# A change to a kernel

A Trainium2 kernel in raw Bass. Each change is traced through the code before it is run; then its result is given, and at the end why.

## The inputs

The reference program's inputs, by name, type and shape:

~~~text
x: float32 [3125, 256]
src: int32 [50000]
dst: int32 [50000]
edge_attr_16: float32 [50000, 16]
edge_attr_3: float32 [50000, 3]
edge_attr_4: float32 [50000, 4]
L0_gnn_W_up0: float32 [64, 64]
L0_gnn_W_up1: float32 [64, 64]
L0_gnn_M1: float32 [16, 64]
L0_gnn_M2: float32 [64, 64]
L0_gnn_M3: float32 [64, 64]
L0_gnn_M4: float32 [64, 256]
L0_gnn_W_lin0: float32 [64, 64]
L0_gnn_W_lin1: float32 [64, 64]
L0_gnn_Wsc0: float32 [64, 64]
L0_gnn_Wsc1: float32 [64, 64]
L0_gnn_Wc0: float32 [64, 5]
L0_gnn_Wc1: float32 [64, 4]
L0_gnn_WB0: float32 [64, 64]
L0_gnn_WB1: float32 [64, 64]
L0_gnn_gamma0: float32 [64]
L0_gnn_beta0: float32 [64]
L0_gnn_gamma1: float32 [64]
L0_ffn_Wr: float32 [256, 8]
L0_ffn_br: float32 [8]
L0_ffn_W1: float32 [8, 256, 256]
L0_ffn_b1: float32 [8, 256]
L0_ffn_g1: float32 [8, 256]
L0_ffn_be1: float32 [8, 256]
L0_ffn_m1: float32 [8, 256]
L0_ffn_v1: float32 [8, 256]
L0_ffn_W2: float32 [8, 256, 256]
L0_ffn_b2: float32 [8, 256]
L0_ffn_g2: float32 [8, 256]
L0_ffn_be2: float32 [8, 256]
L0_ffn_m2: float32 [8, 256]
L0_ffn_v2: float32 [8, 256]
L0_ffn_Wo: float32 [8, 256, 256]
L0_ffn_bo: float32 [8, 256]
L1_gnn_lin_src_w0: float32 [64, 64]
L1_gnn_lin_src_w1: float32 [64, 64]
L1_gnn_lin_dst_w0: float32 [64, 64]
L1_gnn_lin_dst_w1: float32 [64, 64]
L1_gnn_tp1_w00: float32 [64, 64]
L1_gnn_tp1_w11: float32 [64, 64]
L1_gnn_tp1_w01: float32 [64, 64]
L1_gnn_tp1_w10: float32 [64, 64]
L1_gnn_tp2_w00: float32 [64, 64]
L1_gnn_tp2_w11: float32 [64, 64]
L1_gnn_tp2_w01: float32 [64, 64]
L1_gnn_tp2_w10: float32 [64, 64]
L1_gnn_lin_hidden_w0: float32 [64, 64]
L1_gnn_lin_hidden_w1: float32 [64, 64]
L1_gnn_lin_scalar_w: float32 [64, 64]
L1_ffn_Wg: float32 [256, 8]
L1_ffn_bg: float32 [8]
L1_ffn_bias: float32 [8]
L1_ffn_W1: float32 [8, 256, 512]
L1_ffn_b1: float32 [8, 512]
L1_ffn_W2: float32 [8, 512, 256]
L1_ffn_b2: float32 [8, 256]
~~~

## The kernel

This version passes the check below. Parts that the changes do not touch are left out, as marked.

~~~python
from contextlib import ExitStack
import numpy as np
import concourse.bass as bass
from concourse import mybir
F32 = mybir.dt.float32
I32 = mybir.dt.int32
U32 = mybir.dt.uint32
ALU = mybir.AluOpType
ACT = mybir.ActivationFunctionType
AX = mybir.AxisListType.X
N, D, C, E = 3125, 256, 64, 50000
P = 125
NT = N // P
CT = 5
CHUNKS = NT // CT
CN = CT * P
ET = E // P
GT = 4
# ... lines 19 to 21 left out
R, HID = 16, 64
UNROLL = 4
PASSES = (G - 4) // UNROLL
ACC_ROWS = 26 * 128
T2 = 448
NEXP = 8
H1 = 256
H2 = 512
SPLIT = (0, 375, 625)
LN_EPS, BN_EPS = 1e-5, 1e-3
# ... lines 32 to 37 stand in the diff
class Buffers:
    pass
def bc(ap, n, axis):
    v = ap.unsqueeze(axis)
    shape = list(v.shape)
    shape[axis] = n
    return v.broadcast_to(shape)
def linker(eng, sem):
    def link(ins):
        ins.then_inc(sem, 1)
        eng.wait_ge(sem, 1)
        eng.sem_inc(sem, -1)
    return link
def tell(eng, ins, own, *sems):
    ins.then_inc(own, 1)
    eng.wait_ge(own, 1)
    eng.sem_inc(own, -1)
    for s in sems:
        eng.sem_inc(s, 1)
class Signals:
    SHARED = {"dve_step", "act_step", "variance", "deviation", "h_ready", "turned", "hT_ready", "h_free",
              "gates_in_psum", "logits_ready", "exps_ready", "gates_ready", "gates_turned", "gates_T_ready",
              "bias_in_psum", "hidden_in_psum", "hidden_ready", "out_in_psum", "out_added"}
    def __init__(self, nc, ctx):
        self.nc, self.ctx, self.shared = nc, ctx, {}
    def get(self, phase, name):
        if name not in self.SHARED:
            return self.ctx.enter_context(self.nc.semaphore(f"{phase}_{name}"))
# ... lines 66 to 71 stand in the diff
    def sem(name):
        return S.signals.get("su", name)
    S.x = sb("x_nodes", [P, NT, D])
    S.ident = sb("ident", [128, 128])
    S.ones = sb("ones", [P, 128])
    S.src = sb("src_idx", [P, ET], I32)
    S.dst = sb("dst_idx", [P, ET], I32)
    S.dstf = sb("dst_float", [P, ET])
    S.put = sb("scatter_idx", [P, ET], I32)
    S.sh0 = sb("edge_sh", [P, ET, 4])
    S.shn = sb("edge_unit", [P, ET, 3])
    S.q = sb("edge_q", [P, ET])
    S.wh = sb("w_hidden", [128, C])
    S.wm = sb("w_main", [128, D])
    S.lsc = sb("w_scalar", [C, C])
# ... lines 87 to 92 stand in the diff
             for l in range(2)]
# ... lines 94 to 117 stand in the diff
            def _(act):
                act.wait_ge(s_nrm, 1)
                act.sem_inc(s_nrm, -1)
                nc.scalar.activation(nrm[:, :], nrm[:, :], ACT.Sqrt).then_inc(s_root, 1)
            @block.sync
# ... lines 123 to 135 stand in the diff
                link(nc.gpsimd.memset(S.ident[:, :], 0.0))
                link(nc.gpsimd.affine_select(out=S.ident[:, :], in_=S.ident[:, :], compare_op=ALU.not_equal, fill=1.0,
                                             base=0, pattern=[[-1, 128]], channel_multiplier=1))
                link(nc.gpsimd.memset(S.before[:, :], 1.0))
                link(nc.gpsimd.affine_select(out=S.before[:, :], in_=S.before[:, :], compare_op=ALU.is_gt, fill=0.0,
                                             base=0, pattern=[[-1, P]], channel_multiplier=1))
                nc.gpsimd.iota(dumpi[:, :], pattern=[[0, 1]], base=N, channel_multiplier=1).then_inc(s_iota, 1)
# ... lines 143 to 149 stand in the diff
                link(nc.vector.memset(WR[:, :, :], 0.0))
                dve.wait_ge(s_iota, 1)
                nc.vector.tensor_copy(S.dump[:, :], dumpi[:, :])
                dve.wait_ge(s_load, 16 * len(loads))
# ... lines 154 to 162 left out
                link(nc.vector.tensor_tensor(S.shn[:, :, :], ev[:, :, :], bc(nrm[:, :], 3, 2), ALU.mult))
# ... lines 164 to 167 left out
                for i, f in enumerate((k / SQ3, k, k, k)):
# ... lines 169 to 181 left out
                for h in range(2):
                    rows = slice(C * h, C * (h + 1))
                    nc.vector.tensor_scalar(S.wd[rows, 1, rows], pz[4][rows, 0:C], INV_TP, None, ALU.mult)
# ... lines 185 to 188 left out
            def _(pe):
                pe.wait_ge(s_load, 16 * len(loads))
# ... lines 191 to 194 left out
                nc.tensor.matmul(pz[1][:, 0:C], UT[:, 0:2, :].rearrange("p a b -> p (a b)"), F["lh0"], start=True, stop=True)
                nc.tensor.matmul(pz[2][0:C, 0:2 * C], F["lh0"], UT[:, 0:2, :].rearrange("p a b -> p (a b)"),
                                 start=True, stop=True)
                nc.tensor.matmul(pz[2][0:C, 2 * C:4 * C], F["lh1"], UT[:, 2:4, :].rearrange("p a b -> p (a b)"),
                                 start=True, stop=True).then_inc(s_pe, 1)
                pe.wait_ge(s_cp, 2)
                hT = WT[:, 0:2, :].rearrange("p a b -> p (a b)")
                def pair(i):
                    return WR[:, i:i + 2, :].rearrange("p a b -> p (a b)")
                nc.tensor.matmul(pz[3][:, 0:C], hT, F["t00"], start=True, stop=False)
                nc.tensor.matmul(pz[3][:, 0:C], pair(0), F["t11"], start=False, stop=True)
                nc.tensor.matmul(pz[3][:, C:2 * C], hT, F["t01"], start=True, stop=False)
                nc.tensor.matmul(pz[3][:, C:2 * C], pair(2), F["t10"], start=False, stop=True)
                nc.tensor.matmul(pz[3][:, 2 * C:3 * C], pair(4), F["t11"], start=True, stop=True)
                nc.tensor.matmul(pz[5][:, 0:C], hT, S.lsc[:, :], start=True, stop=True)
                nc.tensor.matmul(pz[4][:, 0:C], WDD[:, :, :].rearrange("p a b -> p (a b)"), F["t10"],
                                 start=True, stop=True).then_inc(s_pe, 1)
def statistics(nc, link, x, st):
    for j in range(CT):
        ins = nc.vector.bn_stats(st[:, j, 0:6], x[:, j, :])
    link(ins)
    for j in range(CT):
        ins = nc.vector.bn_aggr(st[:, j, 6:8], st[:, j, 0:6])
# ... lines 218 to 222 left out
        ins = nc.vector.tensor_scalar(h[:, j, :], x[:, j, :], st[:, j, 6:7], st[:, j, 8:9], ALU.subtract, ALU.mult)
    return ins
def normalise(nc, dve, link, x, h, st, s_var, s_std):
    statistics(nc, link, x, st).then_inc(s_var, 1)
    dve.wait_ge(s_std, 1)
    dve.sem_inc(s_std, -1)
    return normed(nc, link, x, h, st)
def root(nc, act, st, s_var, s_std):
    act.wait_ge(s_var, 1)
    act.sem_inc(s_var, -1)
    nc.scalar.activation(st[:, :, 8:9], st[:, :, 8:9], ACT.Sqrt).then_inc(s_std, 1)
def turn(nc, h, ident, pst):
    for i in range(2 * CT):
        j, k = i // 2, i % 2
        ins = nc.tensor.transpose(pst[:, i // 4, (i % 4) * P:(i % 4 + 1) * P], h[:, j, k * 128:(k + 1) * 128],
                                  ident[0:P, 0:P])
    return ins
def turned(nc, pst, hT):
    for i in range(3):
        n = min(4, 2 * CT - 4 * i) // 2
        o = hT[:, :, 2 * i * P:(2 * i + n) * P].rearrange("p k (j e) -> p j k e", j=n)
        ins = nc.scalar.copy(o, pst[:, i, 0:2 * n * P].rearrange("p (j k e) -> p j k e", j=n, k=2))
    return ins
def linear(nc, hT, w0, w1, pso):
    for j in range(CT):
        for k, w in enumerate((w0, w1)):
            o = (j % 2) * 256 + k * 128
            ins = nc.tensor.matmul(pso[:, j // 2, o:o + 128], hT[:, k, j * P:(j + 1) * P], w, start=True, stop=True)
    return ins
def banks(pso, b):
    n = min(2, CT - 2 * b)
    return pso[:, b, 0:256 * n].rearrange("p (n d) -> p n d", d=256), slice(2 * b, 2 * b + n)
def first_nodes(nc, ctx, I, S):
    def sem(name):
        return S.signals.get("fn", name)
    with ExitStack() as loc:
        def tb(name, shape, dt=F32):
# ... lines 260 to 280 stand in the diff
                    sp.sem_inc(s_upc, -1)
# ... lines 282 to 333 stand in the diff
        self.slot = c % 2
        self.use = it * (UNROLL // 2) + (c // 2 + 1)
        self.deep = c % UNROLL
        self.deep_use = it + (c // UNROLL + 1)
def edge_buffers(nc, loc, S, name):
    def tb(n, shape, dt=F32):
        return loc.enter_context(nc.sbuf_tensor(f"{name}_{n}", shape, dt))
    def sem(n):
        return S.signals.get(name, n)
# ... lines 343 to 345 left out
    B.row = [tb(f"dst_row{s}", [128, GE], I32) for s in range(2)]
# ... lines 347 to 366 left out
def edge_pool(nc, pool, B, table, got, acc):
    def gather(e):
# ... lines 369 to 372 left out
        for j in range(GT):
            pool.indirect_dma_start(got(e.deep, j), None, table,
                                    bass.IndirectOffsetOnAxis(B.take_i[e.deep][:, j:j + 1], 0)).then_inc(B.got[e.deep], 16)
    def scatter(e, before):
        if before is not None:
            pool.wait_ge(B.put[before.slot], 16 * GT * before.use)
# ... lines 379 to 384 left out
        for j in range(GT):
            pool.indirect_dma_start(acc[j], bass.IndirectOffsetOnAxis(B.put_i[e.slot][:, j:j + 1], 0),
                                    B.sum[e.slot][:, j, :], None, compute_op=ALU.add).then_inc(B.put[e.slot], 16)
# ... lines 388 to 401 left out
def load_row(sp, I, B, e):
    sp.wait_ge(B.row_free, 1)
    sp.sem_inc(B.row_free, -1)
    sp.dma_start(B.row[e.slot][:, :], I["dst_row"][:, bass.ds(e.g * GE, GE)].broadcast_to([128, GE])).then_inc(
        B.row_in[e.slot], 16)
def make_same(nc, dve, S, B, e):
    dve.wait_ge(B.msg_free, 1)
    dve.sem_inc(B.msg_free, -1)
    dve.wait_ge(B.row_in[e.slot], 16 * e.use)
# ... lines 411 to 414 left out
def target(nc, dve, S, B, e):
    dve.wait_ge(B.put_free, 1)
    dve.sem_inc(B.put_free, -1)
    nc.vector.tensor_copy(B.put_i[e.slot][:, :], S.put[:, bass.ds(e.g * GT, GT)]).then_inc(B.put_ready, 1)
# ... lines 419 to 424 left out
        ins = nc.tensor.matmul(pss[:, j // 2, (j % 2) * D:(j % 2 + 1) * D], B.same[e.slot][:, j, :],
                               B.msg[e.slot][:, j, :], start=True, stop=True)
# ... lines 427 to 435 left out
        ins = nc.scalar.copy(B.sum[e.slot][:, 2 * b:2 * b + 2, :],
                             pss[:, b, :].rearrange("p (n d) -> p n d", d=D))
    tell(act, ins, B.own, B.sum_ready, B.sum_ps_free)
def first_edges(nc, ctx, I, S):
    with ExitStack() as loc:
        def tb(name, shape, dt=F32):
            return loc.enter_context(nc.sbuf_tensor(f"e1_{name}", shape, dt))
        def sem(n):
            return S.signals.get("e1", n)
# ... lines 445 to 464 left out
        s_w, rbf_in = sem("weights"), [sem(f"rbf_in{s}") for s in range(2)]
        rbf_free, s_m, s_r, s_wp, wp_free, w_ready, w_free = (sem(n) for n in (
            "rbf_free", "hidden_in_psum", "hidden_ready", "tpw_in_psum", "tpw_psum_free", "tpw_ready", "tpw_free"))
        s_link, s_zeroed = sem("dve_step"), sem("blocks_zeroed")
        repeat_ready, count_ready = sem("repeats_ready"), sem("counts_ready")
        def rbf_load(sp, e):
            sp.wait_ge(rbf_free, 1)
            sp.sem_inc(rbf_free, -1)
            sp.dma_start(rbf[e.slot][:, :], I["rbfT"][:, bass.ds(e.g * HE, HE)]).then_inc(rbf_in[e.slot], 16)
        with nc.Block() as block:
            @block.sync
            def _(sp):
                sp.wait_ge(s_zeroed, 1)
                for h in range(2):
                    for to, n in ((M1, "M1"), (M2, "M2"), (M3, "M3")):
                        k = to.shape[0] // 2
                        sp.dma_start(to[h * k:(h + 1) * k, h, :], I[n]).then_inc(s_w, 16)
                    sp.dma_start(M4[h * HID:(h + 1) * HID, :], I["M4"]).then_inc(s_w, 16)
# ... lines 483 to 491 left out
            def _(pe):
                pe.sem_inc(rbf_free, 2)
                pe.sem_inc(B.msg_free, 2)
                pe.wait_ge(s_w, 16 * 8)
                def mlp1(e):
                    pe.wait_ge(rbf_in[e.slot], 16 * e.use)
                    pe.sem_inc(B.passed, 1)
                    nc.tensor.matmul(ps_m[0][:, 0:HE], M1[:, :, :].rearrange("p a b -> p (a b)"), rbf[e.slot][:, :], start=True, stop=True).then_inc(s_m, 1)
# ... lines 500 to 503 left out
                def tpw(e):
# ... lines 505 to 508 left out
                    for j in range(GT):
                        half = slice(j // 2 * HID, (j // 2 + 1) * HID)
# ... lines 511 to 534 left out
            def _(act):
# ... lines 536 to 563 left out
                def sums(e):
                    sums_done(act, B)
                    sum_copy(nc, act, B, e, pss)
# ... lines 567 to 589 left out
            def _(dve):
# ... lines 591 to 594 left out
                dve.sem_inc(s_zeroed, 1)
# ... lines 596 to 600 left out
                def index(e):
                    nc.vector.tensor_copy(B.take_i[e.deep][:, :], S.src[:, bass.ds(e.g * GT, GT)]).then_inc(B.idx_ready, 1)
# ... lines 603 to 658 left out
def load_sums(sp, acc, to, s_in, c):
    for i in range(GT):
        rows = acc[i][0:N, :].rearrange("(p t) d -> p t d", t=NT)
        sp.dma_start(to[:, i, :, :], rows[:, bass.ds(c * CT, CT), :]).then_inc(s_in, 16)
def last_nodes(nc, ctx, I, S):
    def sem(name):
        return S.signals.get("ln", name)
    with ExitStack() as loc:
        def tb(name, shape, dt=F32):
            return loc.enter_context(nc.sbuf_tensor("ln_" + name, shape, dt))
        room = tb("acc", [P, 2 * GT * CT, D])
        a4 = [room[:, i * GT * CT:(i + 1) * GT * CT, :].rearrange("p (g t) d -> p g t d", t=CT) for i in range(2)]
        big = room[:, 0:NT, :]
        h = tb("sum", [P, CT, D])
        hT = [tb(f"hT{i}", [128, 2, CN]) for i in range(2)]
        A, Bm, sq = tb("A", [P, CT, D]), tb("B", [P, CT, D]), tb("sq", [P, CT, 3, C])
        vv, a2, t1, t2, t3 = (tb(n, [P, CT, C]) for n in ("vv", "a2", "t1", "t2", "t3"))
        bd = tb("bd", [128, 4, 128])
# ... lines 677 to 679 left out
        fac, gam = S.fac, S.gam
        pst = loc.enter_context(nc.psum_tensor("ln_pst", [128, 3, 512], F32))
        pso = loc.enter_context(nc.psum_tensor("ln_pso", [P, 3, 512], F32))
        pstat = loc.enter_context(nc.psum_tensor("ln_pstat", [128, 2, 512], F32))
        s_in = [sem(f"acc_in{i}") for i in range(2)]
        (s_bz, s_w, s_a4free, s_h, s_t, s_hT, s_A, s_Ac, s_B, s_t2, s_o, s_od, s_link, s_st, s_sq, s_var, s_std, s_cent,
         s_pass) = (sem(n) for n in (
             "bd_zero", "weights", "acc_free", "sum_ready", "turned", "hT_ready", "A_in_psum", "A_ready", "B_ready",
             "B_turned", "out_in_psum", "out_used", "dve_step", "stat_in_psum", "squares_ready", "variance", "deviation",
             "centred", "dma_waits_passed"))
        s_sqv, s_all = sem("vector_squares_ready"), sem("all_added")
# ... lines 691 to 696 stand in the diff
                sp.sem_inc(s_bz, -1)
# ... lines 698 to 728 stand in the diff
                    dve.sem_inc(s_Ac, -1)
                    A0, A1 = A[:, :, 0:C], A[:, :, C:D].rearrange("p t (k c) -> p t k c", k=3)
                    TT(a2[:, :, :], A0, A0, ALU.mult)
                    link(TT(sq[:, :, :, :], A1, A1, ALU.mult))
                    link(TT(vv[:, :, :], sq[:, :, 0, :], sq[:, :, 1, :], ALU.add))
                    TT(t1[:, :, :], A0, w(wc0, 3), ALU.mult)
                    link(TT(vv[:, :, :], vv[:, :, :], sq[:, :, 2, :], ALU.add))
                    TT(t2[:, :, :], vv[:, :, :], w(wc0, 4), ALU.mult)
                    TT(t3[:, :, :], vv[:, :, :], w(wc0, 2), ALU.mult)
                    link(TT(t1[:, :, :], t1[:, :, :], w(wc0, 1), ALU.add))
                    link(TT(t2[:, :, :], t2[:, :, :], w(wc0, 0), ALU.add))
                    TT(t1[:, :, :], t1[:, :, :], a2[:, :, :], ALU.mult)
                    link(TT(t2[:, :, :], t2[:, :, :], A0, ALU.mult))
                    link(TT(t1[:, :, :], t1[:, :, :], t2[:, :, :], ALU.add))
                    TT(Bm[:, :, 0:C], t1[:, :, :], t3[:, :, :], ALU.add)
                    TT(t2[:, :, :], A0, w(wc1, 1), ALU.mult)
                    TT(vv[:, :, :], vv[:, :, :], w(wc1, 3), ALU.mult)
                    link(TT(a2[:, :, :], a2[:, :, :], w(wc1, 2), ALU.mult))
                    TT(t2[:, :, :], t2[:, :, :], w(wc1, 0), ALU.add)
                    link(TT(a2[:, :, :], a2[:, :, :], vv[:, :, :], ALU.add))
                    link(TT(t2[:, :, :], t2[:, :, :], a2[:, :, :], ALU.add))
                    TT(Bm[:, :, C:D].rearrange("p t (k c) -> p t k c", k=3), A1, bc(t2[:, :, :], 3, 2), ALU.mult).then_inc(s_B, 1)
                def to_skip(c):
                    dve.wait_ge(s_o, 1)
                    dve.sem_inc(s_o, -1)
                    for b in range(3):
                        v, r = banks(pso, b)
                        k = S.skip[:, bass.ds(c * CT + r.start, r.stop - r.start), :]
# ... lines 757 to 767 stand in the diff
                dve.sem_inc(s_st, -1)
                link(TS(mu[:, :], pstat[0:P, 0, 0:C], 1.0 / N, None, ALU.mult))
                TT(S.skip[:, :, 0:C], S.skip[:, :, 0:C], bc(mu[:, :], NT, 1), ALU.subtract).then_inc(s_cent, 1)
                dve.wait_ge(s_st, 2)
                dve.sem_inc(s_st, -2)
                TS(fac[:, 0, :], pstat[0:P, 0, C:2 * C], 1.0 / N, None, ALU.mult)
                link(TS(fac[:, 1:4, :].rearrange("p a b -> p (a b)"), pstat[0:P, 1, 0:3 * C], 1.0 / N, None, ALU.mult))
                link(TT(fac[:, 1, :], fac[:, 1, :], fac[:, 2, :], ALU.add))
                link(TT(fac[:, 1, :], fac[:, 1, :], fac[:, 3, :], ALU.add))
                TS(var[:, 0, :], fac[:, 0, :], LN_EPS, None, ALU.add)
                TS(var[:, 1, :], fac[:, 1, :], 1.0 / 3.0, LN_EPS, ALU.mult, ALU.add).then_inc(s_var, 1)
                dve.wait_ge(s_std, 1)
                dve.sem_inc(s_std, -1)
                link(nc.vector.reciprocal(var[:, :, :], var[:, :, :]))
                TT(fac[:, 0, :], var[:, 0, :], gam[:, 0, :], ALU.mult)
                for k in range(3):
                    ins = TT(fac[:, k + 1, :], var[:, 1, :], gam[:, 2, :], ALU.mult)
                link(ins)
            @block.tensor
            def _(pe):
                def sums_turned():
                    pe.wait_ge(s_h, 1)
                    pe.sem_inc(s_h, -1)
                    turn(nc, h, S.ident, pst).then_inc(s_t, 1)
                    pe.wait_ge(s_hT, 1)
                    pe.sem_inc(s_hT, -1)
                def basis_out():
                    pe.wait_ge(s_B, 1)
                    pe.sem_inc(s_B, -1)
                    turn(nc, Bm, S.ident, pst).then_inc(s_t, 1)
                    pe.wait_ge(s_hT, 1)
                    pe.sem_inc(s_hT, -1)
                    linear(nc, hT[1], bd[:, 2, :], bd[:, 3, :], pso).then_inc(s_o, 1)
                pe.wait_ge(s_w, 16 * 11)
                sums_turned()
                linear(nc, hT[0], bd[:, 0, :], bd[:, 1, :], pso).then_inc(s_A, 1)
                with pe.Fori(0, CHUNKS - 1) as c:
# ... lines 805 to 808 left out
                    linear(nc, hT[0], bd[:, 0, :], bd[:, 1, :], pso).then_inc(s_A, 1)
# ... lines 810 to 825 left out
            def _(act):
                def copy_turned(to):
                    act.wait_ge(s_t, 1)
                    act.sem_inc(s_t, -1)
                    turned(nc, pst, to).then_inc(s_hT, 1)
# ... lines 831 to 845 left out
                nc.scalar.activation(big[:, :, C:D], S.skip[:, :, C:D], ACT.Square).then_inc(s_sqv, 1)
                act.wait_ge(s_cent, 1)
                act.sem_inc(s_cent, -1)
                nc.scalar.activation(big[:, :, 0:C], S.skip[:, :, 0:C], ACT.Square).then_inc(s_sq, 1)
                act.wait_ge(s_var, 1)
                act.sem_inc(s_var, -1)
                nc.scalar.activation(var[:, :, :], var[:, :, :], ACT.Sqrt).then_inc(s_std, 1)
def mixture(nc, ctx, I, S, layer, out=None):
# ... lines 854 to 856 left out
    def sem(name):
        return S.signals.get(pre, name)
    with ExitStack() as loc:
        def tb(name, shape, dt=F32):
            return loc.enter_context(nc.sbuf_tensor(pre + name, shape, dt))
        h, st, hT = tb("h", [P, CT, D]), tb("st", [P, CT, 9]), tb("hT", [128, 2, CN])
        next_hT = tb("next_hT", [128, 2, CN])
        a4 = tb("acc", [P, GT, CT, D]) if layer else None
        hid1 = [tb(f"hid{i}", [128, hid, CN]) for i in range(2)]
# ... lines 866 to 871 left out
        wg = tb("weights", [P, NT, NEXP])
        wgn = tb("next_weights", [P, CT, NEXP])
        wT = tb("weights_T", [NEXP, CN])
        psh = loc.enter_context(nc.psum_tensor(pre + "psh", [128, 4, 512], F32))
        pso = loc.enter_context(nc.psum_tensor(pre + "pso", [P, 3, 512], F32))
        pst = loc.enter_context(nc.psum_tensor(pre + "pst", [128, 512], F32))
        psg = pst[0:P, 0:CT * NEXP]
        bn = tb("bn", [128, 5, 2, 16]) if layer == 0 else None
        b1 = None if layer == 0 else tb("b1", [128, 32])
        (s_w, s_in, s_free4, s_var, s_std, s_h, s_t, s_hT, s_g, s_lg, s_ex, s_wg, s_wt, s_wT, s_b, s_bd, s_m, s_ev, s_o, s_od,
         s_hTc, s_link, s_bnv, s_bns, s_aff, s_pass, s_iota, s_x, s_out) = (sem(n) for n in (
             "small_weights", "acc_in", "acc_free", "variance", "deviation", "h_ready", "turned", "hT_ready", "gates_in_psum",
             "logits_ready", "exps_ready", "gates_ready", "gates_turned", "gates_T_ready", "bias_in_psum", "bias_added",
             "hidden_in_psum", "hidden_ready", "out_in_psum", "out_added", "hT_moved", "dve_step", "bn_variance", "bn_deviation",
             "affine_ready", "dma_waits_passed", "iota", "x_ready", "stored"))
        smalls = [(wr[:, :, :], (I["Wr"] if layer == 0 else I["Wg"]).rearrange("(k p) e -> p k e", p=128)),
                  (bo[:, :], I["bo"] if layer == 0 else I["b2"])]
        if layer == 0:
            smalls += [(br[:, 0, :], I["br"].broadcast_to([P, NEXP])), (bn[:, :, :, :], I["bn"])]
        else:
            smalls += [(br[:, 0, :], I["bg"].broadcast_to([P, NEXP])), (br[:, 1, :], I["bias"].broadcast_to([P, NEXP])), (b1[:, :], I["b1"])]
        with nc.Block() as block:
            @block.sync
# ... lines 895 to 900 stand in the diff
                        sp.wait_ge(s_free4, 1)
                        sp.sem_inc(s_free4, -1)
                        load_sums(sp, S.acc[1], a4, s_in, c)
                    with sp.Fori(0, CHUNKS) as c:
                        sp.wait_ge(s_x, 1)
                        sp.sem_inc(s_x, -1)
                        sp.dma_start(rows[:, bass.ds(c * CT, CT), :], S.x[:, bass.ds(c * CT, CT), :]).then_inc(s_out, 16)
                    sp.wait_ge(s_out, 16 * CHUNKS)
# ... lines 909 to 912 left out
            def _(dve):
# ... lines 914 to 917 left out
                dve.wait_ge(s_w, 16 * len(smalls))
                if layer == 0:
# ... lines 920 to 932 left out
                def norm_begin(n):
                    x = S.x[:, bass.ds(n * CT, CT), :]
                    if layer == 0:
                        k = S.skip[:, bass.ds(n * CT, CT), :]
# ... lines 937 to 939 left out
                    if layer:
                        dve.wait_ge(s_in, 16 * GT * n + 16 * GT)
                        dve.sem_inc(s_pass, 1)
# ... lines 943 to 947 left out
                    statistics(nc, link, x, st).then_inc(s_var, 1)
                def norm_end(n):
                    dve.wait_ge(s_std, 1)
                    dve.sem_inc(s_std, -1)
                    normed(nc, link, S.x[:, bass.ds(n * CT, CT), :], h, st).then_inc(s_h, 1)
                def gates_begin(n):
# ... lines 954 to 956 left out
                    if layer == 0:
                        link(nc.vector.tensor_reduce(s1[:, :, 0], lg[:, :, :], AX, ALU.max))
                        TT(lg[:, :, :], lg[:, :, :], bc(s1[:, :, 0], NEXP, 2), ALU.subtract).then_inc(s_lg, 1)
# ... lines 960 to 987 left out
                def experts(c, ahead):
# ... lines 989 to 996 left out
                    for e in range(NEXP):
                        dve.wait_ge(s_o, 1)
                        dve.sem_inc(s_o, -1)
# ... lines 1000 to 1024 left out
            def _(act):
# ... lines 1026 to 1031 left out
                else:
                    act.wait_ge(s_w, 16 * len(smalls))
                def deviation():
                    root(nc, act, st, s_var, s_std)
                def turned_round(i):
                    act.wait_ge(s_t, 1)
                    act.sem_inc(s_t, -1)
                    n = min(4, 2 * CT - 4 * i) // 2
                    o = next_hT[:, :, 2 * i * P:(2 * i + n) * P].rearrange("p k (j e) -> p j k e", j=n)
                    nc.scalar.copy(o, pst[:, 0:2 * n * P].rearrange("p (j k e) -> p j k e", j=n, k=2)).then_inc(s_hT, 1)
                def exps():
# ... lines 1043 to 1048 left out
                    nc.scalar.copy(hT[:, :, :], next_hT[:, :, :]).then_inc(s_hTc, 1)
                def weights_round(i):
# ... lines 1051 to 1053 left out
                    nc.scalar.copy(wT[:, lo:hi], pst[0:NEXP, 0:hi - lo]).then_inc(s_wT, 1)
# ... lines 1055 to 1093 left out
            def _(pe):
                pe.wait_ge(s_w, 16 * len(smalls))
# ... lines 1096 to 1104 left out
                def output(w, e, src):
# ... lines 1106 to 1111 left out
                    ins.then_inc(s_o, 1)
                def turn_round(i):
# ... lines 1114 to 1122 left out
                    ins.then_inc(s_t, 1)
# ... lines 1124 to 1155 left out
                def experts(ahead):
# ... lines 1157 to 1183 left out
                    else:
                        for e in range(NEXP):
                            for m in range(hid):
# ... lines 1187 to 1189 left out
                                hidden(W[0], e, hT, m)
# ... lines 1191 to 1207 left out
                with pe.Fori(0, CHUNKS - 1) as c:
# ... lines 1209 to 1212 left out
def second_nodes(nc, ctx, I, S):
    def sem(name):
        return S.signals.get("sn", name)
# ... lines 1216 to 1222 stand in the diff
            "dve_step", "variance", "deviation", "h_ready", "turned", "hT_ready", "vectors_in_psum", "row_ready", "table",
            "row_free"))
        with nc.Block() as block:
# ... lines 1226 to 1254 stand in the diff
                        o = (j % 2) * 256
                        nc.tensor.matmul(pso[:, j // 2, o:o + C], hT[:, 0, j * P:(j + 1) * P], S.wd[:, 0, 0:C], start=True, stop=True)
# ... lines 1257 to 1275 stand in the diff
            return loc.enter_context(nc.sbuf_tensor(f"e2_{name}", shape, dt))
        def sem(n):
            return S.signals.get("e2", n)
        B = edge_buffers(nc, loc, S, "e2")
        got = [tb(f"got{s}", [P, GT, C + T2]) for s in range(UNROLL)]
# ... lines 1281 to 1288 left out
        p_t = loc.enter_context(nc.psum_tensor("e2_pt", [128, 512], F32))
        p_h = loc.enter_context(nc.psum_tensor("e2_ph", [C, 512], F32))
        p_c = loc.enter_context(nc.psum_tensor("e2_pc", [P, 2, 512], F32))
        pss = loc.enter_context(nc.psum_tensor("e2_pss", [P, 2, 512], F32))
# ... lines 1293 to 1296 left out
        with nc.Block() as block:
            @block.sync
            def _(sp):
                load_experts(nc, sp, S, 1)
                with sp.Fori(0, G // UNROLL) as it:
                    for c in range(UNROLL):
                        load_row(sp, I, B, Edge(it, c))
            @block.gpsimd
            def _(pool):
                edge_pool(nc, pool, B, S.table2, lambda s, j: got[s][:, j, C:C + T2], S.acc[1])
            @block.tensor
            def _(pe):
                pe.sem_inc(B.msg_free, 2)
                def turn_in(e):
                    pe.wait_ge(y_ready, 1)
                    pe.sem_inc(y_ready, -1)
                    for j in range(GT):
                        ins = nc.tensor.transpose(p_t[:, j * P:(j + 1) * P], got[e.deep][:, j, 0:128], S.ident[0:P, 0:P])
                    ins.then_inc(yx_ps, 1)
# ... lines 1316 to 1350 left out
            def _(act):
# ... lines 1352 to 1354 left out
                def yx_copy():
                    act.wait_ge(yx_ps, 1)
                    act.sem_inc(yx_ps, -1)
                    nc.scalar.copy(yx[:, :], p_t[:, 0:GE]).then_inc(yx_ready, 1)
# ... lines 1359 to 1413 left out
            def _(dve):
# ... lines 1415 to 1422 left out
                def index(e):
                    nc.vector.tensor_copy(B.take_i[e.deep][:, :], S.src[:, bass.ds(e.g * GT, GT)]).then_inc(B.idx_ready, 1)
# ... lines 1425 to 1489 left out
def expert_weights(nc, ctx, S, layer, shapes, arrays):
    S.mw[layer] = [ctx.enter_context(nc.sbuf_tensor(f"mw{layer}_{i}", s, F32)) for i, s in enumerate(shapes)]
    S.mw_loads[layer] = [(t[:, :, :, :].rearrange("p e k h -> p (e k) h"), a.rearrange("e (k p) h -> p (e k) h", p=128))
                         for t, a in zip(S.mw[layer], arrays)]
def load_experts(nc, sp, S, layer):
    for to, fr in S.mw_loads[layer]:
        sp.dma_start(to, fr).then_inc(S.s_mw[layer], 16)
def program(nc, I, out):
    S = State()
    with ExitStack() as ctx:
        S.signals = Signals(nc, ctx)
        for layer in range(2):
            S.s_mw[layer] = ctx.enter_context(nc.semaphore(f"experts{layer}_in"))
        S.mw_in = {0: [(S.s_mw[0], 48)], 1: [(S.s_mw[1], 32)]}
        setup(nc, ctx, I, S)
        with ExitStack() as experts:
            expert_weights(nc, experts, S, 0, [[128, NEXP, 2, H1]] * 3, [I["eW1"], I["eW2"], I["eWo"]])
            S.skip = experts.enter_context(nc.sbuf_tensor("skip", [P, NT, D], F32))
            S.fac = experts.enter_context(nc.sbuf_tensor("node_scale", [P, 4, C], F32))
            S.gam = experts.enter_context(nc.sbuf_tensor("gammas", [P, 3, C], F32))
# ... lines 1510 to 1518 left out
def planar(a, axis):
    a = np.moveaxis(np.asarray(a), axis, -1)
    v = a[..., C:].reshape(a.shape[:-1] + (C, 3))
    v = np.swapaxes(v, -1, -2).reshape(a.shape[:-1] + (3 * C,))
    return np.ascontiguousarray(np.moveaxis(np.concatenate([a[..., :C], v], axis=-1), -1, axis))
def kernel(**inputs):
    import concourse.bacc as bacc
    from concourse.bass_utils import run_bass_kernel_spmd as run
    a = {k: np.asarray(v) for k, v in inputs.items()}
    g0, g1, f0, f1 = "L0_gnn_", "L1_gnn_", "L0_ffn_", "L1_ffn_"
    def tiled(v):
        return np.swapaxes(v.reshape((ET, P) + v.shape[1:]), 0, 1)
# ... lines 1531 to 1533 left out
    arrays = {
# ... lines 1535 to 1539 left out
        "M4": np.concatenate([m4[:, 0], m4[:, 2], m4[:, 1], m4[:, 3]], axis=1),
        "Wup0": a[g0 + "W_up0"], "Wup1": a[g0 + "W_up1"], "Wsc0": a[g0 + "Wsc0"], "Wsc1": a[g0 + "Wsc1"],
        "Wlin0": a[g0 + "W_lin0"], "Wlin1": a[g0 + "W_lin1"], "WB0": a[g0 + "WB0"], "WB1": a[g0 + "WB1"],
        "Wc0r": a[g0 + "Wc0"].T.reshape(1, 5 * C), "Wc1r": a[g0 + "Wc1"].T.reshape(1, 4 * C),
        "gam": np.concatenate([a[g0 + "gamma0"], a[g0 + "beta0"], a[g0 + "gamma1"]]).reshape(1, 3 * C),
        "lsc": a[g1 + "lin_scalar_w"],
        "Wr": planar(a[f0 + "Wr"], 0), "br": a[f0 + "br"].reshape(1, NEXP), "bo": planar(a[f0 + "bo"], 1),
        "bn": np.stack([np.stack([columns(a[f0 + n + s]) for s in "12"], 1) for n in ("g", "b", "be", "m", "v")], 1),
        "eW1": planar(a[f0 + "W1"], 1), "eW2": a[f0 + "W2"], "eWo": planar(a[f0 + "Wo"], 2),
        "Wg": planar(a[f1 + "Wg"], 0), "bg": a[f1 + "bg"].reshape(1, NEXP), "bias": a[f1 + "bias"].reshape(1, NEXP),
        "fW1": planar(a[f1 + "W1"], 1), "b1": columns(a[f1 + "b1"]), "fW2": planar(a[f1 + "W2"], 2),
        "b2": planar(a[f1 + "b2"], 1),
    }
    fac = {"ls0T": a[g1 + "lin_src_w0"].T, "ls1T": a[g1 + "lin_src_w1"].T,
# ... lines 1554 to 1559 stand in the diff
        v = np.ascontiguousarray(v)
# ... lines 1561 to 1567 stand in the diff
    return np.concatenate([y[:, :C], np.swapaxes(y[:, C:].reshape(N, 3, C), 1, 2).reshape(N, 3 * C)], axis=1)
~~~

## The check

Each version is built for the chip and then run in the instruction-level simulator with its race detector on. The run must end, and the outputs must be finite and agree with the reference within bounds. A version can fail by a data race, a semaphore race, a deadlock, NaN or inf, wrong values, a read of memory that it has not written, or a refusal by the build. The simulator fills memory that was never written with NaN and refuses most reads of bytes that still belong to an earlier tile.

## Change 1, to the kernel above

~~~diff
--- before.py
+++ after.py
@@ -32,6 +32,7 @@
 SQ3 = float(np.sqrt(3.0))
 INV_TP = float(1.0 / np.sqrt(2 * C))
 INV_MUL = float(1.0 / np.sqrt(C))
+FACTORS = ("ls0T", "ls1T", "w00", "w11", "w01", "w10", "lh0", "lh1", "t00", "t11", "t01", "t10")
 class State:
     def __init__(self):
         self.mw, self.mw_loads, self.mw_in, self.s_mw = {}, {}, {}, {}
@@ -66,6 +67,9 @@
         if name not in self.shared:
             self.shared[name] = self.ctx.enter_context(self.nc.semaphore(name))
         return self.shared[name]
+def zero_sums(sp, S, layer):
+    for a in S.acc[layer]:
+        sp.dma_start(a.rearrange("(p t) d -> p t d", t=ACC_ROWS // 128), bc(S.zero[:, :], ACC_ROWS // 128, 1)).then_inc(S.zeroed, 16)
 def setup(nc, ctx, I, S):
     def sb(name, shape, dt=F32):
         return ctx.enter_context(nc.sbuf_tensor(name, shape, dt))
@@ -87,6 +91,8 @@
     S.wd = sb("w_vector", [128, 2, 128])
     S.before = sb("earlier_mask", [P, P])
     S.dump = sb("dump_row", [P, 1])
+    S.zero = sb("zero", [128, D])
+    S.x_in, S.zeroed = sem("x_in"), sem("su_acc_zeroed")
     S.table1 = nc.dram_tensor("table1", (N, D), F32, kind="Internal").ap()
     S.table2 = nc.dram_tensor("table2", (N, T2), F32, kind="Internal").ap()
     S.acc = [[nc.dram_tensor(f"acc{l}_{i}", (ACC_ROWS, D), F32, kind="Internal").ap() for i in range(GT)]
@@ -94,24 +100,22 @@
     with ExitStack() as loc:
         def tb(name, shape, dt=F32):
             return loc.enter_context(nc.sbuf_tensor(name, shape, dt))
-        zero = tb("zero", [128, 26, D])
         ev = tb("edge_vec", [P, ET, 3])
         sq = tb("edge_sq", [P, ET, 3])
         nrm = tb("edge_norm", [P, ET])
         dumpi = tb("dump_int", [P, 1], I32)
-        fac = tb("factors", [C, 20, C])
+        fac = tb("factors", [C, len(FACTORS), C])
         UT = tb("prod_T", [C, 4, C])
         WT = tb("full_T", [C, 4, C])
         WR = tb("scaled_T", [C, 6, C])
         WDD = tb("wd_twice", [C, 2, C])
         pz = [loc.enter_context(nc.psum_tensor(f"pz{i}", [128, 512], F32)) for i in range(8)]
-        s_load, s_zeroed, s_zero, s_out = sem("su_loaded"), sem("su_acc_zeroed"), sem("su_zero_ready"), sem("su_x")
+        s_load, s_zero = sem("su_loaded"), sem("su_zero_ready")
         s_iota, s_link, s_ulink, s_pe, s_cp = sem("su_iota"), sem("su_dve_step"), sem("su_pool_step"), sem("su_product"), sem("su_copied")
-        NAMES = ["ls0T", "ls1T", "w00", "w11", "w01", "w10", "lh0", "lh1", "t00", "t11", "t01", "t10"]
         loads = [(S.src[:, :], I["src_pt"]), (S.dst[:, :], I["dst_pt"]), (ev[:, :, :], I["ea3"]), (S.sh0[:, :, :], I["ea4"]),
                  (S.lsc[:, :], I["lsc"])]
-        loads += [(fac[:, i, :], I["fac_" + n]) for i, n in enumerate(NAMES)]
-        F = {n: fac[:, i, :] for i, n in enumerate(NAMES)}
+        loads += [(fac[:, 0:len(FACTORS), :], I["factors"])]
+        F = {n: fac[:, i, :] for i, n in enumerate(FACTORS)}
         s_nrm, s_root = sem("su_norm_sq"), sem("su_norm")
         with nc.Block() as block:
             @block.scalar
@@ -123,13 +127,11 @@
             def _(sp):
                 for to, fr in loads:
                     sp.dma_start(to, fr).then_inc(s_load, 16)
-                sp.dma_start(S.x[:, :, :], I["x"].rearrange("(p t) d -> p t d", t=NT)).then_inc(s_out, 16)
+                rows = I["x"].rearrange("(p t) d -> p t d", t=NT)
+                for c in range(CHUNKS):
+                    sp.dma_start(S.x[:, c * CT:(c + 1) * CT, :], rows[:, c * CT:(c + 1) * CT, :]).then_inc(S.x_in, 16)
                 sp.wait_ge(s_zero, 1)
-                for l in range(2):
-                    for i in range(GT):
-                        sp.dma_start(S.acc[l][i].rearrange("(p t) d -> p t d", t=26), zero[:, :, :]).then_inc(s_zeroed, 16)
-                sp.wait_ge(s_zeroed, 16 * 2 * GT)
-                sp.wait_ge(s_out, 16)
+                zero_sums(sp, S, 0)
             @block.gpsimd
             def _(pool):
                 link = linker(pool, s_ulink)
@@ -143,7 +145,7 @@
             @block.vector
             def _(dve):
                 link = linker(dve, s_link)
-                nc.vector.memset(zero[:, :, :], 0.0).then_inc(s_zero, 1)
+                nc.vector.memset(S.zero[:, :], 0.0).then_inc(s_zero, 1)
                 nc.vector.memset(S.ones[:, :], 1.0)
                 nc.vector.memset(S.wm[0:C, 2 * C:3 * C], 0.0)
                 nc.vector.memset(S.wd[:, :, :], 0.0)
@@ -260,21 +262,22 @@
             return loc.enter_context(nc.sbuf_tensor(name, shape, dt))
         h, st, hT = tb("fn_h", [P, CT, D]), tb("fn_st", [P, CT, 9]), tb("fn_hT", [128, 2, CN])
         up = tb("fn_up", [P, CT, D])
-        bd = tb("fn_bd", [128, 4, 128])
+        bd = tb("fn_bd", [128, 2, 2, 128])
         pst = loc.enter_context(nc.psum_tensor("fn_pst", [128, 3, 512], F32))
-        pso = loc.enter_context(nc.psum_tensor("fn_pso", [P, 3, 512], F32))
+        pso = loc.enter_context(nc.psum_tensor("fn_pso", [P, CT, 512], F32))
         s_bz, s_w, s_link, s_h, s_t, s_hT = sem("bd_zero"), sem("weights"), sem("dve_step"), sem("h_ready"), sem("turned"), sem("hT_ready")
         s_hfree, s_own = sem("h_free"), sem("act_step")
-        s_var, s_std = sem("variance"), sem("deviation")
-        s_up, s_upc, s_sc, s_scc, s_upd, s_upg = sem("up"), sem("up_copied"), sem("skip"), sem("skip_copied"), sem("table"), sem("table_ok")
+        s_var, s_std, s_pass = sem("variance"), sem("deviation"), sem("dma_waits_passed")
+        s_o, s_oc, s_upc, s_upd, s_upg = sem("out_in_psum"), sem("out_copied"), sem("up_copied"), sem("table"), sem("table_ok")
         with nc.Block() as block:
             @block.sync
             def _(sp):
                 sp.wait_ge(s_bz, 1)
                 sp.sem_inc(s_bz, -1)
-                for i, (a, b) in enumerate(((I["Wup0"], I["Wup1"]), (I["Wup1"], I["Wup1"]), (I["Wsc0"], I["Wsc1"]), (I["Wsc1"], I["Wsc1"]))):
-                    sp.dma_start(bd[0:C, i, 0:C], a).then_inc(s_w, 16)
-                    sp.dma_start(bd[C:128, i, C:128], b).then_inc(s_w, 16)
+                for half, kinds in enumerate(((("Wup0", "Wup1"), ("Wsc0", "Wsc1")), (("Wup1", "Wup1"), ("Wsc1", "Wsc1")))):
+                    for i, (a, b) in enumerate(kinds):
+                        sp.dma_start(bd[0:C, half, i, 0:C], I[a]).then_inc(s_w, 16)
+                        sp.dma_start(bd[C:128, half, i, C:128], I[b]).then_inc(s_w, 16)
                 rows = S.table1.rearrange("(p t) d -> p t d", t=NT)
                 with sp.Fori(0, CHUNKS) as c:
                     sp.wait_ge(s_upc, 1)
@@ -282,52 +285,67 @@
                     sp.dma_start(rows[:, bass.ds(c * CT, CT), :], up[:, :, :]).then_inc(s_upd, 16)
                     sp.wait_ge(s_upd, 16 * c + 16)
                     sp.sem_inc(s_upg, 1)
+                sp.wait_ge(S.zeroed, 16 * GT)
             @block.vector
             def _(dve):
                 link = linker(dve, s_link)
-                nc.vector.memset(bd[:, :, :], 0.0).then_inc(s_bz, 1)
+                nc.vector.memset(bd[:, :, :, :], 0.0).then_inc(s_bz, 1)
                 with dve.Fori(0, CHUNKS) as c:
+                    dve.wait_ge(S.x_in, 16 * c + 16)
+                    dve.sem_inc(s_pass, 1)
                     normalise(nc, dve, link, S.x[:, bass.ds(c * CT, CT), :], h, st, s_var, s_std).then_inc(s_h, 1)
                     dve.wait_ge(s_hfree, 1)
                     dve.sem_inc(s_hfree, -1)
             @block.tensor
             def _(pe):
                 pe.wait_ge(s_w, 16 * 8)
-                with pe.Fori(0, CHUNKS) as c:
+                def turn_in():
                     pe.wait_ge(s_h, 1)
                     pe.sem_inc(s_h, -1)
                     turn(nc, h, S.ident, pst).then_inc(s_t, 1)
+                def out():
                     pe.wait_ge(s_hT, 1)
                     pe.sem_inc(s_hT, -1)
-                    linear(nc, hT, bd[:, 0, :], bd[:, 1, :], pso).then_inc(s_up, 1)
-                    pe.wait_ge(s_scc, 1)
-                    pe.sem_inc(s_scc, -1)
-                    linear(nc, hT, bd[:, 2, :], bd[:, 3, :], pso).then_inc(s_sc, 1)
-                    pe.wait_ge(s_scc, 1)
-                    pe.sem_inc(s_scc, -1)
+                    pe.wait_ge(s_oc, 1)
+                    pe.sem_inc(s_oc, -1)
+                    for j in range(CT):
+                        for k in range(2):
+                            ins = nc.tensor.matmul(pso[:, j, k * 256:(k + 1) * 256], hT[:, k, j * P:(j + 1) * P],
+                                                   bd[:, k, :, :].rearrange("p a b -> p (a b)"), start=True, stop=True)
+                    ins.then_inc(s_o, 1)
+                pe.sem_inc(s_oc, 1)
+                turn_in()
+                with pe.Fori(0, CHUNKS - 1) as c:
+                    out()
+                    turn_in()
+                out()
             @block.scalar
             def _(act):
                 act.sem_inc(s_upg, 1)
-                with act.Fori(0, CHUNKS) as c:
-                    root(nc, act, st, s_var, s_std)
+                def turned_in():
                     act.wait_ge(s_t, 1)
                     act.sem_inc(s_t, -1)
                     act.sem_inc(s_hfree, 1)
                     turned(nc, pst, hT).then_inc(s_hT, 1)
-                    act.wait_ge(s_up, 1)
-                    act.sem_inc(s_up, -1)
+                def out(c):
+                    act.wait_ge(s_o, 1)
+                    act.sem_inc(s_o, -1)
                     act.wait_ge(s_upg, 1)
                     act.sem_inc(s_upg, -1)
-                    for b in range(3):
-                        v, r = banks(pso, b)
-                        ins = nc.scalar.copy(up[:, r, :], v)
-                    tell(act, ins, s_own, s_scc, s_upc)
-                    act.wait_ge(s_sc, 1)
-                    act.sem_inc(s_sc, -1)
-                    for b in range(3):
-                        v, r = banks(pso, b)
-                        ins = nc.scalar.copy(S.skip[:, bass.ds(c * CT + r.start, r.stop - r.start), :], v)
-                    ins.then_inc(s_scc, 1)
+                    v = pso[:, :, :].rearrange("p j (k i e) -> p j k i e", k=2, i=2)
+                    for j in range(CT):
+                        nc.scalar.copy(S.skip[:, bass.ds(c * CT + j, 1), :].rearrange("p a (k e) -> p (a k) e", k=2), v[:, j, :, 1, :])
+                        ins = nc.scalar.copy(up[:, j, :].rearrange("p (k e) -> p k e", k=2), v[:, j, :, 0, :])
+                    tell(act, ins, s_own, s_oc, s_upc)
+                root(nc, act, st, s_var, s_std)
+                turned_in()
+                with act.Fori(0, CHUNKS - 1) as c:
+                    root(nc, act, st, s_var, s_std)
+                    out(c)
+                    turned_in()
+                out(CHUNKS - 1)
+                act.wait_ge(s_oc, 1)
+                act.sem_inc(s_oc, -1)
 class Edge:
     def __init__(self, it, c):
         self.g = it * UNROLL + c
@@ -691,6 +709,8 @@
         with nc.Block() as block:
             @block.sync
             def _(sp):
+                load_sums(sp, S.acc[0], a4[0], s_in[0], 0)
+                load_sums(sp, S.acc[0], a4[1], s_in[1], 1)
                 for to, fr in ((wc0, I["Wc0r"]), (wc1, I["Wc1r"]), (gam, I["gam"])):
                     sp.dma_start(to[:, :, :].rearrange("p a b -> p (a b)"), fr.broadcast_to([P, fr.shape[1]])).then_inc(s_w, 16)
                 sp.wait_ge(s_bz, 1)
@@ -698,31 +718,27 @@
                 for i, (a, b) in enumerate(((I["Wlin0"], I["Wlin1"]), (I["Wlin1"], I["Wlin1"]), (I["WB0"], I["WB1"]), (I["WB1"], I["WB1"]))):
                     sp.dma_start(bd[0:C, i, 0:C], a).then_inc(s_w, 16)
                     sp.dma_start(bd[C:128, i, C:128], b).then_inc(s_w, 16)
-                def sums_in(c, slot):
+                for c in range(2, CHUNKS):
                     sp.wait_ge(s_a4free, 1)
                     sp.sem_inc(s_a4free, -1)
-                    load_sums(sp, S.acc[0], a4[slot], s_in[slot], c)
-                with sp.Fori(0, CHUNKS // 2) as it:
-                    for slot in range(2):
-                        sums_in(it * 2 + slot, slot)
-                sums_in(CHUNKS - 1, 0)
+                    load_sums(sp, S.acc[0], a4[c % 2], s_in[c % 2], c)
             @block.vector
             def _(dve):
                 link = linker(dve, s_link)
                 nc.vector.memset(bd[:, :, :], 0.0).then_inc(s_bz, 1)
-                dve.sem_inc(s_a4free, 2)
                 dve.wait_ge(s_w, 16 * 11)
                 TT, TS = nc.vector.tensor_tensor, nc.vector.tensor_scalar
                 def w(t, i):
                     return bc(t[:, i, :], CT, 1)
-                def sums(it, slot):
+                def sums(it, slot, freed=True):
                     a = a4[slot]
                     dve.wait_ge(s_in[slot], 16 * GT * it + 16 * GT)
                     dve.sem_inc(s_pass, 1)
                     TT(a[:, 0, :, :], a[:, 0, :, :], a[:, 1, :, :], ALU.add)
                     link(TT(a[:, 2, :, :], a[:, 2, :, :], a[:, 3, :, :], ALU.add))
                     link(TT(h[:, :, :], a[:, 0, :, :], a[:, 2, :, :], ALU.add))
-                    dve.sem_inc(s_a4free, 1)
+                    if freed:
+                        dve.sem_inc(s_a4free, 1)
                     dve.sem_inc(s_h, 1)
                 def basis():
                     dve.wait_ge(s_Ac, 1)
@@ -757,11 +773,15 @@
                         ins = TT(k, k, v, ALU.add)
                     ins.then_inc(s_od, 1)
                 sums(0, 0)
-                with dve.Fori(0, CHUNKS // 2) as it:
+                with dve.Fori(0, CHUNKS // 2 - 1) as it:
                     for slot in range(2):
                         basis()
                         sums(it + slot, 1 - slot)
                         to_skip(it * 2 + slot)
+                for c in range(CHUNKS - 3, CHUNKS - 1):
+                    basis()
+                    sums((c + 1) // 2, (c + 1) % 2, freed=False)
+                    to_skip(c)
                 basis()
                 to_skip(CHUNKS - 1)
                 dve.wait_ge(s_st, 1)
@@ -895,6 +915,9 @@
             def _(sp):
                 for to, fr in smalls:
                     sp.dma_start(to, fr).then_inc(s_w, 16)
+                if layer == 0:
+                    zero_sums(sp, S, 1)
+                    sp.wait_ge(S.zeroed, 16 * 2 * GT)
                 if layer:
                     rows = out.rearrange("(p t) d -> p t d", t=NT)
                     with sp.Fori(0, CHUNKS) as c:
@@ -1216,7 +1239,8 @@
     with ExitStack() as loc:
         def tb(name, shape, dt=F32):
             return loc.enter_context(nc.sbuf_tensor("sn_" + name, shape, dt))
-        row, st, hT = tb("row", [P, CT, T2]), tb("st", [P, CT, 9]), tb("hT", [128, 2, CN])
+        row = [tb(f"row{i}", [P, CT, T2]) for i in range(2)]
+        st, hT = tb("st", [P, CT, 9]), tb("hT", [128, 2, CN])
         pst = loc.enter_context(nc.psum_tensor("sn_pst", [128, 3, 512], F32))
         pso = loc.enter_context(nc.psum_tensor("sn_pso", [P, 3, 512], F32))
         s_link, s_var, s_std, s_h, s_t, s_hT, s_d, s_row, s_tab, s_rowfree = (sem(n) for n in (
@@ -1226,29 +1250,38 @@
             @block.sync
             def _(sp):
                 rows = S.table2.rearrange("(p t) d -> p t d", t=NT)
-                with sp.Fori(0, CHUNKS) as c:
+                def store(c, slot):
                     sp.wait_ge(s_row, 1)
                     sp.sem_inc(s_row, -1)
-                    sp.dma_start(rows[:, bass.ds(c * CT, CT), :], row[:, :, :]).then_inc(s_tab, 16)
+                    sp.dma_start(rows[:, bass.ds(c * CT, CT), :], row[slot][:, :, :]).then_inc(s_tab, 16)
                     sp.wait_ge(s_tab, 16 * c + 16)
                     sp.sem_inc(s_rowfree, 1)
+                with sp.Fori(0, CHUNKS // 2) as it:
+                    for slot in range(2):
+                        store(it * 2 + slot, slot)
+                store(CHUNKS - 1, 0)
             @block.vector
             def _(dve):
                 link = linker(dve, s_link)
-                dve.sem_inc(s_rowfree, 1)
-                with dve.Fori(0, CHUNKS) as c:
-                    x = S.x[:, bass.ds(c * CT, CT), :]
+                dve.sem_inc(s_rowfree, 2)
+                def norm(c, slot):
+                    x, h = S.x[:, bass.ds(c * CT, CT), :], row[slot][:, :, 0:D]
                     dve.wait_ge(s_rowfree, 1)
                     dve.sem_inc(s_rowfree, -1)
-                    link(normalise(nc, dve, link, x, row[:, :, 0:D], st, s_var, s_std))
+                    link(normalise(nc, dve, link, x, h, st, s_var, s_std))
                     dve.sem_inc(s_h, 1)
-                    link(nc.vector.tensor_tensor(x, x, row[:, :, 0:D], ALU.add))
+                    link(nc.vector.tensor_tensor(x, x, h, ALU.add))
+                with dve.Fori(0, CHUNKS // 2) as it:
+                    for slot in range(2):
+                        norm(it * 2 + slot, slot)
+                norm(CHUNKS - 1, 0)
             @block.tensor
             def _(pe):
-                with pe.Fori(0, CHUNKS) as c:
+                def turn_in(slot):
                     pe.wait_ge(s_h, 1)
                     pe.sem_inc(s_h, -1)
-                    turn(nc, row, S.ident, pst).then_inc(s_t, 1)
+                    turn(nc, row[slot], S.ident, pst).then_inc(s_t, 1)
+                def out():
                     pe.wait_ge(s_hT, 1)
                     pe.sem_inc(s_hT, -1)
                     for j in range(CT):
@@ -1257,19 +1290,33 @@
                         ins = nc.tensor.matmul(pso[:, j // 2, o + C:o + 3 * C], hT[:, 1, j * P:(j + 1) * P], S.wd[:, 1, :],
                                                start=True, stop=True)
                     ins.then_inc(s_d, 1)
+                turn_in(0)
+                with pe.Fori(0, CHUNKS // 2) as it:
+                    for slot in range(2):
+                        out()
+                        turn_in(1 - slot)
+                out()
             @block.scalar
             def _(act):
-                with act.Fori(0, CHUNKS) as c:
-                    root(nc, act, st, s_var, s_std)
+                def turned_in():
                     act.wait_ge(s_t, 1)
                     act.sem_inc(s_t, -1)
                     turned(nc, pst, hT).then_inc(s_hT, 1)
+                def out(slot):
                     act.wait_ge(s_d, 1)
                     act.sem_inc(s_d, -1)
                     for b in range(3):
                         v, r = banks(pso, b)
-                        ins = nc.scalar.copy(row[:, r, D:T2], v[:, :, 0:3 * C])
+                        ins = nc.scalar.copy(row[slot][:, r, D:T2], v[:, :, 0:3 * C])
                     ins.then_inc(s_row, 1)
+                root(nc, act, st, s_var, s_std)
+                turned_in()
+                with act.Fori(0, CHUNKS // 2) as it:
+                    for slot in range(2):
+                        root(nc, act, st, s_var, s_std)
+                        out(slot)
+                        turned_in()
+                out(0)
 def second_edges(nc, ctx, I, S):
     with ExitStack() as loc:
         def tb(name, shape, dt=F32):
@@ -1554,6 +1601,7 @@
            "w00": a[g1 + "tp1_w00"], "w11": a[g1 + "tp1_w11"], "w01": a[g1 + "tp1_w01"], "w10": a[g1 + "tp1_w10"],
            "lh0": a[g1 + "lin_hidden_w0"], "lh1": a[g1 + "lin_hidden_w1"],
            "t00": a[g1 + "tp2_w00"], "t11": a[g1 + "tp2_w11"], "t01": a[g1 + "tp2_w01"], "t10": a[g1 + "tp2_w10"]}
+    arrays["factors"] = np.stack([fac[n] for n in FACTORS], axis=1)
     nc = bacc.Bacc("TRN2", target_bir_lowering=False, num_devices=1)
     feed = {}
     def given(name, v):
@@ -1561,7 +1609,6 @@
         feed["in_" + name] = v
         return nc.dram_tensor("in_" + name, v.shape, mybir.dt.from_np(v.dtype), kind="ExternalInput").ap()
     I = {name: given(name, v) for name, v in arrays.items()}
-    I.update({"fac_" + name: given("fac_" + name, v) for name, v in fac.items()})
     out = nc.dram_tensor("out", (N, D), F32, kind="ExternalOutput").ap()
     program(nc, I, out)
     y = run(nc, [feed], core_ids=[0]).results[0]["out"]
~~~

### Trace

1. Hunks in order.
 - FACTORS constant: 12 names.
 - `zero_sums`: four DMAs from broadcast `S.zero` into `S.acc[layer]`, on `S.zeroed`.
 - setup: `S.zero` [128, 256], `S.x_in`, `fac` [64, 12, 64] filled by one load. x is now loaded as five DMAs on `S.x_in`. The waits on `s_zeroed` and `s_out` are removed.
 - first_nodes: `bd` [128,2,2,128], `pso` with 5 banks, a software pipeline, new `s_oc`, `s_o`, `s_pass`, and waits on `S.x_in` and `S.zeroed`.
 - last_nodes: the first two sum loads move earlier, later loads become a Python loop, and `freed` gates `s_a4free`.
 - mixture: layer 0 zeroes `S.acc[1]`.
 - second_nodes: two `row` tiles and a pipeline.
 - kernel: the `factors` array.

2. Factors. `np.stack([fac[n] ...], axis=1)` of twelve [64,64] arrays gives [64,12,64], which matches `fac[:, 0:12, :]`. `loads` now has 6 entries, and every wait is `16 * len(loads)`, or 96. That is the full total, so it holds only when all six have landed. `F[n]` uses the same order as the stack. Closed.

3. Zeroing. `S.zero` is set by `memset(S.zero[:, :], 0.0).then_inc(s_zero, 1)`, and sync waits for 1 before `zero_sums(sp, S, 0)`. Source and destination are both [128,26,256]; repeating a source is allowed by the Trainium skill's DMA page. `S.acc[0]` is first scattered into in first_edges, after first_nodes' `sp.wait_ge(S.zeroed, 16 * GT)`, 64 of 64 issued. Layer 1 adds four more and waits for 128 of 128. Each wait equals everything issued so far, so no partial count can satisfy it.

4. PSUM in first_nodes: `pst` takes 3 banks and `pso` 5, or 8 of 8; setup's eight `pz` tensors belong to a closed `loc`. A matmul writes 256 fp32 columns at `k * 256`, and two fill one 2 KiB bank. Each is a single `start=True, stop=True`, so the second clearing bits loses nothing. The copy view `(k i e)` picks i=0 for up and i=1 for skip, which agrees with `bd[.., half, i, ..]`.

5. First_nodes pipeline. PE does turn 0, then out 0, turn 1, ..., out 4. ACT does root 0, turned 0, then root 1, out 0, turned 1, and so on.
 - Can `turn` of chunk 1 overwrite `pst` while ACT reads it? PE out 0 waited `s_hT`, which follows ACT's copies.
 - Can `turned` of chunk 1 overwrite `hT` under out 0? ACT waits `s_o` and then `s_t`, both after those matmuls.
 - `pso`: out 1 waits for `s_oc`, raised by `tell` after ACT's out 0. Initial 1 plus five gives six; PE takes five, ACT one.
 - `up` is guarded by `s_upg`, one initial plus one per finished store.
 - Deadlock: root 1 needs statistics 1, which needs `s_hfree` from turned 0, already given. No cycle appears.

6. x loads. Setup's sync issues
 `sp.dma_start(S.x[:, c * CT:(c + 1) * CT, :], rows[...]).then_inc(S.x_in, 16)`
 for c = 0 to 4, with no wait between them. The removed `sp.wait_ge(s_out, 16)` has no replacement in setup. The vector queue in first_nodes then does `dve.wait_ge(S.x_in, 16 * c + 16)`: 16, 32, 48, 64, 80. Question: does 16 mean chunk 0 has landed? All five DMAs may be in flight on one semaphore. The Trainium skill's DMA page says that each DMA's 16 comes from engines that finish independently, and that with two DMAs sharing a semaphore a wait for 16·(k+1) can pass before DMA k has landed. Chunk 0 could have 12 of its 16 while chunk 1 has 4; the sum is 16, and `bn_stats` reads x chunk 0 with partitions missing.

7. Does anything else close this? The x DMAs go out on the sync queue after the loads, but the same page says completion is not FIFO per issuing engine. Setup's vector code waits `s_load`, a different semaphore. `S.zeroed` is first waited for at the end of first_nodes' sync body, and on another semaphore. Whether the end of the setup block drains DMAs is not shown; the old text's explicit `wait_ge(s_out, 16)` at that place does not rely on it. The last wait, 80, is a full total, but the first four are not. Contrast `row_in[e.slot]` and `s_in[slot]`, which keep a semaphore per slot, and `s_upd`, where sync waits between stores. Here different increments can meet one wait. `dve.sem_inc(s_pass, 1)` orders nothing before the read.

8. last_nodes. Chunks 0 and 1 load on `s_in[0]` and `s_in[1]` separately. The frees are `sums(0,0)` and two in the single Fori trip (`CHUNKS // 2 - 1` = 1), or three; sync consumes three for chunks 2, 3, 4. The tail does c=2: `sums(1, 1)`, and c=3: `sums(2, 0)`, waiting for 192 on `s_in[0]`, loaded for chunks 0, 2, 4. Chunk 2's load is issued after DVE's wait for chunk 0 passed. Balanced, five basis and five skip calls.

9. second_nodes. `s_rowfree` starts at 2; norm 2 needs store 0. Store 0 needs out 0, which comes after root 1, which comes from norm 1, so no circle. PE's out 1 waits `s_hT` of chunk 1, which ACT gives only after its copies of out 0 from `pso`. Each store is waited for before the next is issued, so `s_tab` has a single DMA in flight. Slots alternate 0,1,0,1,0 on all queues, and `D:T2` is 192 wide as `3 * C`.

10. Weighing. The pipelines and index arithmetic close. What stays open is `S.x_in`: five unordered DMAs on one semaphore, with intermediate waits that mixed increments can satisfy. It is met in the first trip of first_nodes, ahead of everything later. The resulting read of `S.x` would also be unordered, but the ambiguous wait itself comes first. The forecast is a semaphore race on `S.x_in`.

Verdict before the run: it fails with a semaphore race (chance of passing: 14 in 100).

### Result

The version failed with a semaphore race.

~~~text
SemaphoreRace: DVE (I-237) waits for semaphore $102 su_x_in >= 16, which can be met by SP (I-63) (incremented it to 16) and also by SP (I-67) (incremented it to 80): on hardware the wait may pass after either.
~~~

## Trying a fix

Steps 6 and 7 found it: I-237 is the vector wait for 16 on `su_x_in`; I-63 and I-67 are the first and fifth x loads. Each load after the first must be issued only once its predecessors' increments have arrived, without using more semaphores.

~~~diff
--- before.py
+++ after.py
@@ -130,4 +130,6 @@
                 rows = I["x"].rearrange("(p t) d -> p t d", t=NT)
                 for c in range(CHUNKS):
+                    if c:
+                        sp.wait_ge(S.x_in, 16 * c)
                     sp.dma_start(S.x[:, c * CT:(c + 1) * CT, :], rows[:, c * CT:(c + 1) * CT, :]).then_inc(S.x_in, 16)
                 sp.wait_ge(s_zero, 1)
~~~

Sync now waits for 16, 32, 48 and 64 before loads 1 to 4, so every increment that a vector wait does not count is ordered after those it does count. The vector waits stay per chunk, and the fifth load can still be in flight when setup's sync body ends. No semaphore or buffer is added, and these waits depend only on earlier loads, so no deadlock arises. A second fault in the new pipelines or in left-out lines remains the main risk. Chance of passing: 85 in 100.

The patched version passed the check.

The pass confirms that ordering the loads removes the race, and the check found no second fault; it was not run on a chip. The patch cures the fault and keeps the waits per chunk. It gives up overlap among the x loads, and `zero_sums` is held behind four of them. "Each load after the first must be issued only once" is too strong: a vector wait for all 80, or a semaphore per chunk, would also do.

## Why change 1 failed

The rule comes from the message and the Trainium skill's DMA page: a semaphore shared by unordered DMAs in flight does not tell, at a count below their total, which one has landed. The kernel before the change loaded x in one DMA and waited `sp.wait_ge(s_out, 16)`.

A chip could be harmed too (not run). By that page, 125 partitions give k = 5 on HWDGE, so the sequencer writes 11 of the 16 at once for each DMA. Two DMAs already give 22, so the vector wait can pass before chunk 0 lands, unless the end of the setup block waits for the DMAs, which the printed code does not show.

The trace in hindsight. Step 6 decided it, with step 7 ruling out other ordering. One example in step 6 is false: "Chunk 0 could have 12 of its 16 while chunk 1 has 4". By the DMA page's rule, 125 partitions use k = 5 engines, so an issued DMA posts 16 − 5 = 11 at once. Chunk 1 would show at least 11, and two DMAs sum to 22 before any data lands, which is worse than the 16 claimed; the conclusion stands. The failing run settles step 7's doubt as the detector sees it: the end of the setup block does not wait for these DMAs, since the wait for 16 behind it can still be met by either of two increments. It also shows that the fifth load's increment is ordered neither after the wait for 16 nor after the increments of the first load. The trace named no second fault, and the patched version showed none.

To carry over. When one DMA is split into several that share a semaphore, with a wait per piece, check that each wait equals the total issued by then, or that the issuer waits between pieces or each piece has its own semaphore.
